# A change to a kernel

A Trainium2 kernel in raw Bass. Each change is traced through the code before it is run; then its result is given, and at the end why.

## The inputs

From the reference program:

~~~python
kernel_name = 'mk_recurrent_d2_jaxref_r8_8e7c6c'
~~~

The reference program's inputs, by name, type and shape:

~~~text
L0_attn_x: float32 [1, 2048, 128]
L0_attn_Wq: float32 [128, 128]
L0_attn_bq: float32 [128]
L0_attn_Wk: float32 [128, 128]
L0_attn_bk: float32 [128]
L0_attn_Wv: float32 [128, 128]
L0_attn_bv: float32 [128]
L0_ffn_Wqkv: float32 [384, 128]
L0_ffn_bqkv: float32 [384]
L0_ffn_Wo: float32 [128, 128]
L0_ffn_bo: float32 [128]
L0_ffn_g1: float32 [128]
L0_ffn_be1: float32 [128]
L0_ffn_g2: float32 [128]
L0_ffn_be2: float32 [128]
L0_ffn_Wg: float32 [8, 128]
L0_ffn_W1: float32 [8, 128, 512]
L0_ffn_b1: float32 [8, 512]
L0_ffn_W2: float32 [8, 512, 128]
L0_ffn_b2: float32 [8, 128]
L1_attn_W_qkv: float32 [128, 384]
L1_attn_W_out: float32 [128, 128]
L1_ffn_g1: float32 [128]
L1_ffn_g2: float32 [128]
L1_ffn_Wq: float32 [128, 128]
L1_ffn_Wkc: float32 [32, 128]
L1_ffn_Wvc: float32 [32, 128]
L1_ffn_Wo: float32 [128, 128]
L1_ffn_Wr: float32 [8, 128]
L1_ffn_expert_bias: float32 [8]
L1_ffn_sW1: float32 [128, 128]
L1_ffn_sW2: float32 [128, 128]
L1_ffn_sW3: float32 [128, 128]
L1_ffn_eW1: float32 [8, 128, 128]
L1_ffn_eW2: float32 [8, 128, 128]
L1_ffn_eW3: float32 [8, 128, 128]
~~~

## The kernel

This version passes the check below. Parts that the changes do not touch are left out, as marked.

~~~python
from contextlib import ExitStack
import concourse.bass as bass
from concourse import mybir
P = 128
T = 2048
NT = T // P
D = 128
F32 = mybir.dt.float32
F32R = mybir.dt.float32r
I32 = mybir.dt.int32
U32 = mybir.dt.uint32
ALU = mybir.AluOpType
ACT = mybir.ActivationFunctionType
AX = mybir.AxisListType
# ... lines 15 to 29 left out
REGION = 23872
HM = 4
DM = D // HM
# ... lines 33 to 49 stand in the diff
NCH = T // CH
FINISH = 3
EARLY = 9
# ... lines 53 to 59 left out
    def take(self, *shape):
        words = 1
        for d in shape:
            words *= d
        assert self.at + words <= self.size, (self.at, words, self.size)
        a = self.tensor[:, self.at:self.at + words]
        self.at += words
        names = "abcd"[:len(shape)]
        if len(shape) == 1:
            return a
        return a.rearrange(f"p ({' '.join(names)}) -> p {' '.join(names)}", **dict(zip(names, shape)))
class Link:
    def __init__(self, engine, sem):
        self.engine, self.sem, self.n = engine, sem, 0
    def mark(self, ins):
        self.n += 1
        ins.then_inc(self.sem, 1)
    def wait(self):
        self.engine.wait_ge(self.sem, self.n)
    def __call__(self, ins):
        self.mark(ins)
        self.wait()
def at(a, i):
    if isinstance(i, int):
# ... lines 84 to 87 left out
def over_tiles(engine, tile, ahead):
    tile(0, 0, first=True, more=ahead < NT)
    tile(1, 1)
    with engine.Fori(1, NT // 2 - 1) as j:
        for parity in range(2):
            tile(j * 2 + parity, parity)
    tile(NT - 2, 0, more=ahead < 2)
    tile(NT - 1, 1, more=False)
def still(i, ahead):
# ... lines 97 to 102 stand in the diff
        found.append((at, at + n))
        at += n
    return found
def bass_recurrent_two_layers(nc, A, out):
    with ExitStack() as ctx:
        def sb(name, shape, dt=F32):
            return ctx.enter_context(nc.sbuf_tensor(name, shape, dt))
        def sem(name):
            return ctx.enter_context(nc.semaphore(name))
        ps = ctx.enter_context(nc.psum_tensor("ps", [P, 8, 512], F32))
# ... lines 113 to 115 left out
        region = Region(sb("region", [P, REGION]), REGION)
# ... lines 117 to 134 left out
        ident = sb("ident", [P, P])
        ones = sb("ones", [P, P])
        before = sb("before", [P, P])
# ... lines 138 to 159 left out
        slot = sb("slot", [P, NT], U32)
# ... lines 161 to 181 left out
        e13 = sb("e13", [P, ES, 2 * D])
# ... lines 183 to 210 left out
        region.reset()
        om = region.take(NT, D)
        qkv = region.take(NT, D + 2 * DM)
# ... lines 214 to 237 stand in the diff
        top1 = region.take(NT, 8)
        topi1 = region.take(NT, 8).bitcast(U32)
        mrow = region.take(NT)
# ... lines 241 to 243 left out
        comb = region.take(NT, ES)
# ... lines 245 to 265 left out
        s_w1 = sem("s_w1")
# ... lines 267 to 272 left out
        cross_ready = sem("cross_ready"); twice_ready = sem("twice_ready"); half_done = sem("half_done"); sums_ready = sem("sums_ready")
        sums_stored = sem("sums_stored"); sums_loaded = sem("sums_loaded")
        nx_ready = sem("nx_ready"); parts_ready = sem("parts_ready"); kv_low_ready = sem("kv_low_ready"); q_low_ready = sem("q_low_ready"); copies_ready = sem("copies_ready")
# ... lines 276 to 283 stand in the diff
        h13_filled = sem("h13_filled"); sg_ready = sem("sg_ready"); h1T_ready = sem("h1T_ready"); e_filled = sem("e_filled")
        e_read = sem("e_read"); acc_ready = sem("acc_ready"); g1_ready = sem("g1_ready"); prod_ready = sem("prod_ready")
# ... lines 286 to 291 left out
        scores_of = lambda i: ps[:, 4 + (2 * (i % 2) if i < small else 0):8, :].rearrange("p b c -> p (b c)")[:, 0:(i + 1) * P]
        prob_flat = prob.rearrange("p a b -> p (a b)")
        prob_of = lambda i: prob_flat[:, i % 4 * (T // 2):][:, 0:(i + 1) * P] if i < small else prob[:, i % 2, 0:(i + 1) * P]
        def bank(n):
            return ps[:, n, :]
# ... lines 297 to 304 left out
        after = {EARLY + 1: [("added", 0), ("added", 1)],
                 EARLY + 2: [("added", 2), ("added", 3), ("scaled", 0), ("scaled", 1)],
                 EARLY + 3: [("inputs", 0), ("inputs", 1), ("scaled", 2), ("scaled", 3)],
                 EARLY + 4: [("inputs", 2), ("inputs", 3), ("gate", 0), ("gate", 1), ("gate", 2), ("gate", 3)],
                 EARLY + 5: [("gated", 0), ("gated", 1), ("gated", 2), ("xn1", 0), ("xn1", 1), ("xn1", 2)],
                 EARLY + 6: [("gated", 3), ("xn1", 3)]}
# ... lines 311 to 327 left out
        def _(sp):
            for g, r in enumerate(each_group):
                sp.dma_start(x[:, r, :], A["x"].rearrange("(t p) d -> p t d", p=P)[:, r, :]).then_inc(s_x[g], 16)
            sp.dma_start(w0[:, :], A["w0"]).then_inc(s_w0, 16)
            sp.dma_start(cols0[:, :], A["cols0"]).then_inc(s_w0, 16)
            sp.dma_start(wgT[:, :], A["wgT"]).then_inc(s_w0, 16)
            sp.dma_start(rows0[:, :], A["rows0"].partition_broadcast(P)).then_inc(s_rows0, 16)
            sp.wait_ge(s_zero, 1)
            sp.dma_start(slots_in.rearrange("(w p) d -> p w d", p=P),
                         zeros[:, :].unsqueeze(1).broadcast_to([P, WINDOWS, D])).then_inc(s_zeroed, 16)
            sp.dma_start(w1[:, :, :], A["w1"]).then_inc(s_wexp, 16)
            sp.dma_start(b1_col[:, :, :], A["b1"]).then_inc(s_wexp, 16)
            sp.dma_start(w2[:, :, :, :], A["w2"]).then_inc(s_wexp, 16)
            sp.dma_start(b2_row[:, :, :], A["b2"].partition_broadcast(P)).then_inc(s_wexp, 16)
            sp.dma_start(wl1[:, :], A["wl1"]).then_inc(s_w1, 16)
            sp.dma_start(rows1[:, :], A["rows1"].partition_broadcast(P)).then_inc(s_w1, 16)
            sp.dma_start(rg1_col[:, :], A["g1c"]).then_inc(s_w1, 16)
            sp.dma_start(e13[:, :, :], A["e13"]).then_inc(s_w1, 16)
            sp.dma_start(e2[:, :, :], A["e2"]).then_inc(s_w1, 16)
            sp.wait_ge(scattered, 16 * NT)
            rin = slots_in.rearrange("(w p) d -> p w d", p=P)
            rout = slots_out.rearrange("(w p) d -> p w d", p=P)
            sp.dma_start(xg[:, :, :], rin[:, 0:GROUP, :]).then_inc(xg_loaded, 16)
            with sp.Fori(1, GROUPS) as i:
                sp.wait_ge(xg_turned, i)
                sp.dma_start(xg[:, :, :], rin[:, bass.ds(i * GROUP, GROUP), :]).then_inc(xg_loaded, 16)
                sp.wait_ge(og_ready, i * GROUP)
                sp.dma_start(rout[:, bass.ds((i - 1) * GROUP, GROUP), :], og[:, :, :]).then_inc(og_stored, 16)
            sp.wait_ge(og_ready, GROUPS * GROUP)
            sp.dma_start(rout[:, (GROUPS - 1) * GROUP:GROUPS * GROUP, :], og[:, :, :]).then_inc(og_stored, 16)
            sp.wait_ge(og_stored, 16 * GROUPS)
            sp.wait_ge(sums_ready, 1)
            sp.dma_start(chunk_sums, kvs).then_inc(sums_stored, 16)
            sp.wait_ge(sums_stored, 16)
            sp.wait_ge(x1_ready, NG)
# ... lines 363 to 368 left out
            for j in range(NCH):
                sp.wait_ge(fin_ready, j + 1)
                sp.dma_start(rows_out[:, j * q_:(j + 1) * q_, :], y[:, j * q_:(j + 1) * q_, :]).then_inc(s_out, 16)
            sp.wait_ge(s_out, 16 * NCH)
        @block.gpsimd
        def _(pool):
# ... lines 375 to 393 left out
            pool.sem_inc(s_const, 1)
# ... lines 395 to 414 left out
            for g, r in enumerate(each_group):
                pool.wait_ge(xn_ready, TG * (g + 1))
                pool.tensor_tensor(y[:, r, :], xn[:, r, :], rows(bo_row, TG), ALU.add).then_inc(y0_ready, 1)
# ... lines 418 to 436 left out
            pool.sem_inc(mask_ready, 1)
# ... lines 438 to 444 left out
            def gather(g):
                for t in range(TG * g, TG * (g + 1)):
                    pool.indirect_dma_start(out=moe[:, t, :], out_offset=None, in_=slots_out[:, :],
                                            in_offset=bass.IndirectOffsetOnAxis(ap=slot[:, t:t + 1], axis=0)).then_inc(gathered[g], 16)
# ... lines 449 to 458 left out
            link(pool.tensor_scalar(msq[:, :], msq[:, :], 1e-6, None, ALU.add))
            pool.tensor_tensor(rstdq[:, :], msq[:, :], mhalf[:, :], ALU.pow).then_inc(rstdq_ready, 1)
            pool.wait_ge(s_w1, 80)
# ... lines 462 to 466 left out
            pool.sem_inc(mask_ready, 1)
            pool.wait_ge(prep_ready, 2)
            def chunk_tiles(i, parity, first=False, more=True):
                if not first:
                    if not isinstance(i, int) or i >= 2:
                        pool.wait_ge(s_done, i - 1)
# ... lines 473 to 478 stand in the diff
                               vsum[:, :, :].rearrange("p t (h d) -> p (t h) d", d=D1),
                               sig[:, :, :].rearrange("p t h -> p (t h)").unsqueeze(2).broadcast_to([P, NT * H1, D1]),
# ... lines 481 to 511 stand in the diff
                pool.wait_ge(xh_ready, j + 1)
                pool.tensor_tensor(xl[:, j, :], xnT[:, CH * j:CH * (j + 1)], xh[:, CH * j:CH * (j + 1)].bitcast(F32),
                                   ALU.subtract).then_inc(xl_ready, 1)
        @block.vector
        def _(dve):
            link = Link(dve, dve_step)
            def variances(n, g, src):
                for t in range(TG * g, TG * (g + 1)):
                    link.mark(dve.bn_stats(stats[:, t, :], src[:, t, :]))
# ... lines 521 to 523 left out
            def normalise(n, g, src, dst, ready=None):
                dve.wait_ge(var_ready[n], TG * (g + 1))
                dve.wait_ge(rstd_ready[n], g + 1)
                for t in range(TG * g, TG * (g + 1)):
                    ins = dve.tensor_scalar(dst[:, t, :], src[:, t, :], mv[:, t, 0:1], rstd[:, t:t + 1],
                                            ALU.subtract, ALU.mult)
                    if ready is None:
                        link.mark(ins)
# ... lines 532 to 547 left out
            def residual(g):
# ... lines 549 to 551 left out
                dve.tensor_tensor(y[:, each_group[g], :], bank(k % 2).rearrange("p (t d) -> p t d", t=TG),
                                  y[:, each_group[g], :], ALU.add).then_inc(d_drained, 1)
                dve.wait_ge(d_drained, k + 1)
                variances(1, g, y)
            def norm(g):
# ... lines 557 to 559 left out
                dve.tensor_tensor(y[:, r, :], y[:, r, :], rows(be1_row, TG), ALU.add).then_inc(y_ready, TG)
# ... lines 561 to 572 left out
            def places(_):
# ... lines 574 to 581 left out
                dve.sem_inc(d_drained, 1)
# ... lines 583 to 591 left out
                dve.tensor_copy(slot[:, :], slot_f[:, :]).then_inc(slot_ready, 1)
# ... lines 593 to 602 left out
            def attention_out(i):
# ... lines 604 to 607 left out
                dve.scalar_tensor_tensor(out=s0[:, i, :], in0=bank(k % 2)[:, 0:D], scalar=rinv[:, i:i + 1], in1=bv_row,
                                         op0=ALU.mult, op1=ALU.add).then_inc(d_drained, 1)
# ... lines 610 to 646 left out
            def gate_inputs(g):
# ... lines 648 to 650 left out
                dve.tensor_tensor(moe[:, r, :], moe[:, r, :], rows(be2_row, TG), ALU.add).then_inc(z_ready, 1)
            def gated(g):
# ... lines 653 to 656 left out
                dve.tensor_tensor(x[:, r, :], x[:, r, :], moe[:, r, :], ALU.add).then_inc(x1_ready, 1)
# ... lines 658 to 670 left out
            dve.tensor_tensor(xcum[:, :], xcum[:, :], xsum[:, :], ALU.subtract).then_inc(xsum_ready, 1)
# ... lines 672 to 682 left out
            dve.sem_inc(prep_ready, 1)
            def chunk_scores(i, parity):
# ... lines 685 to 694 left out
                dve.tensor_reduce(mx1[:, :], sm[:, parity, :, :], AX.X, ALU.max).then_inc(mx1_ready, 1)
                dve.wait_ge(mx1_ready, i + 1)
                dve.tensor_tensor(sm[:, parity, :, :], sm[:, parity, :, :], mx1[:, :].unsqueeze(2).broadcast_to([P, H1, CS]),
                                  ALU.subtract).then_inc(sm_ready, 1)
            def chunk_out(i, parity):
# ... lines 700 to 704 left out
                for r, pv in halves:
                    dve.reciprocal(rs1[r, :].rearrange("p (n c) -> p n c", c=2), pv[:, :, 2 * D1:VP]).then_inc(rs1_ready, 1)
# ... lines 707 to 712 left out
            dve.sem_inc(pv_free, 4)
            def cross_scores():
# ... lines 715 to 721 left out
                dve.tensor_reduce(sig[:, :, :].rearrange("p t h -> p (t h)"), ksum[:, :, :].rearrange("p t (h d) -> p (t h) d", d=D1),
                                  AX.X, ALU.add).then_inc(crs_ready, 1)
            def cross_weights():
                dve.wait_ge(sigexp_ready, 1)
                link(dve.tensor_scalar(sig[:, :, :], sig[:, :, :], 2.0, 2.0, ALU.mult, ALU.add))
                dve.reciprocal(sig[:, :, :], sig[:, :, :]).then_inc(cross_ready, 1)
            def chunk_step(i, parity, first=False, more=True):
                chunk_scores(i, parity)
                if isinstance(i, int) and i == 1:
                    cross_scores()
                if isinstance(i, int) and i == NT - 2:
                    cross_weights()
                if not isinstance(i, int) or i >= 2:
# ... lines 735 to 740 left out
            for g in range(4):
                dve.tensor_tensor(o1[:, 4 * g:4 * g + 4, :], o1[:, 4 * g:4 * g + 4, :], vsum[:, 4 * g:4 * g + 4, :],
                                  ALU.add).then_inc(o1_ready, 4)
            for g in range(4):
                drain(D_FILLS["o1T"] + g, q1T[:, 512 * g:512 * (g + 1)])
            dve.wait_ge(o1_ready, NT)
            dve.sem_inc(chunks_done, 1)
            dve.wait_ge(qkv_ready, NT)
# ... lines 749 to 763 stand in the diff
                dve.wait_ge(d_filled, k + 1)
                dve.tensor_copy(kr[0:M_ROWS, 512 * g:512 * (g + 1)], bank(k % 2)[0:M_ROWS, :]).then_inc(d_drained, 1)
            MSTEPS = 3
            def maximum(i, u):
                dve.wait_ge(mx_filled, i * MU + u + 1)
                dve.tensor_reduce(mxp[:, u // HM, u % HM:u % HM + 1], bank(u % 2), AX.X, ALU.max).then_inc(mx_read, 1)
            def cut_maximum(i, parity):
                high, low = (qtile2[:, parity, :, R_ROWS + n] for n in range(2))
                dve.wait_ge(mx_read, i * MU + MU)
                dve.wait_ge(tile_ready, i + 1)
                dve.tensor_reduce(negm[:, :], mxp[:, :, :], AX.X, ALU.max, negate=True).then_inc(m_step, 1)
                dve.wait_ge(m_step, i * MSTEPS + 1)
# ... lines 776 to 795 stand in the diff
            for u in range(MU):
                maximum(0, u)
            cut_maximum(0, 0)
            for u in range(NT - MAX_START):
                maximum(1, u)
            def shared_tile(i, parity, first=False, more=True):
                for t in range(NT):
                    n, u = maximum_at(i, t)
                    if still(n, 0):
# ... lines 805 to 815 stand in the diff
                drain(D_FILLS["omT"] + g, xnT[:, 512 * g:512 * (g + 1)])
            nx2 = om
            for g in range(NG + 1):
                if g < NG:
# ... lines 820 to 822 left out
                    dve.tensor_tensor(xn[:, r, :], bank(k % 2).rearrange("p (t d) -> p t d", t=TG), xn[:, r, :],
                                      ALU.add).then_inc(d_drained, 1)
# ... lines 825 to 835 left out
            dve.tensor_tensor(lg1[:, :, :], bank(k % 2)[:, 0:NT * E1].rearrange("p (t e) -> p t e", t=NT),
                              eb_row.unsqueeze(1).broadcast_to([P, NT, E1]), ALU.add).then_inc(d_drained, 1)
# ... lines 838 to 840 left out
            dve.tensor_tensor(lg1[:, :, :], lg1[:, :, :], wide(mrow[:, :]), ALU.subtract).then_inc(rx_ready, 1)
# ... lines 842 to 851 left out
            dve.tensor_tensor(w12[:, 1, :], top1[:, :, 1], top1[:, :, 0], ALU.subtract).then_inc(rx_ready, 1)
# ... lines 853 to 872 left out
            def add_expert(j, e):
# ... lines 874 to 876 left out
                for t in range(q_):
# ... lines 878 to 881 left out
                    dve.scalar_tensor_tensor(out=a_, in0=bank(4 + e % 2)[:, t * P:(t + 1) * P], scalar=c_, in1=a_,
                                             op0=ALU.mult, op1=ALU.add).then_inc(e_read, 1)
            def finish(j):
# ... lines 885 to 888 left out
                dve.tensor_tensor(y[:, some, :], y[:, some, :], x[:, some, :], ALU.add).then_inc(fin_ready, 1)
            def mixture(j):
# ... lines 891 to 897 left out
                dve.wait_ge(e_read, (j + 1) * ES * (CH // P))
                dve.sem_inc(acc_ready, 1)
# ... lines 900 to 904 left out
        def _(act):
# ... lines 906 to 908 left out
            def projected(n):
                for g in range(4):
                    k = A_FILLS["proj"] + 4 * n + g
                    act.wait_ge(a_filled, k + 1)
                    if n < 3:
                        act.activation(dst[n][:, 512 * g:512 * (g + 1)], bank(2 + k % 2), ACT.Identity,
                                       bias=cols0[:, n:n + 1], scale=1.0).then_inc(a_drained, 1)
                    else:
                        act.activation(v[:, 4 * g:4 * g + 4, :].rearrange("p t d -> p (t d)"), bank(2 + k % 2),
                                       ACT.Copy).then_inc(a_drained, 1)
            def normalise(n, g, src, dst, ready):
                act.wait_ge(rstd_ready[n], g + 1)
                for t in range(TG * g, TG * (g + 1)):
                    act.activation(dst[:, t, :], src[:, t, :], ACT.Identity, bias=shift[:, t:t + 1],
                                   scale=rstd[:, t:t + 1]).then_inc(ready, 1)
# ... lines 924 to 940 left out
            def turned(i, blocks):
                for b in blocks:
# ... lines 943 to 945 left out
                    act.activation(probT[:, k % 2, 0:n], bank(2 + k % 2)[:, 0:n], ACT.Copy).then_inc(a_drained, 1)
# ... lines 947 to 962 left out
            with act.Fori(0, GROUPS) as i:
                for b in range(GROUP):
                    act.wait_ge(h_done, i * GROUP + b + 1)
                    act.activation(hb[:, b, :], bank(2 + b), ACT.Copy).then_inc(hb_ready, 1)
# ... lines 967 to 979 left out
            for g in range(4):
                act.wait_ge(d_drained, D_FILLS["xn1T"] + g + 1)
                act.activation(xtwice[:, n * g:n * (g + 1), :, :],
                               xnT[:, 512 * g:512 * (g + 1)].rearrange("p (n s) -> p n s", s=CS).unsqueeze(2).broadcast_to([P, n, 2, CS]),
                               ACT.Copy).then_inc(twice_ready, 1)
# ... lines 985 to 990 left out
            for g in range(4):
                k = A_FILLS["q1"] + g
                act.wait_ge(a_filled, k + 1)
                act.activation(q1T[:, 512 * g:512 * (g + 1)], bank(2 + k % 2), ACT.Copy).then_inc(a_drained, 1)
            act.wait_ge(a_drained, A_FILLS["q1"] + 4)
            act.sem_inc(prep_ready, 1)
            k = A_FILLS["sums"]
            act.wait_ge(a_filled, k + 1)
            act.activation(kvs, bank(2 + k % 2)[0:NC, 0:2 * D], ACT.Copy).then_inc(sums_ready, 1)
            act.wait_ge(sums_ready, 1)
            act.sem_inc(a_drained, 1)
            def chunk_exponents(i, parity):
                act.wait_ge(sm_ready, i + 1)
                if not isinstance(i, int) or i >= 2:
                    act.wait_ge(p_turned, i - 1)
                act.activation(pe1[:, parity, :, :], sm[:, parity, :, :], ACT.Exp, scale=SC1).then_inc(p_ready, 1)
            def chunk_turned(i):
                act.wait_ge(p_turned, i + 1)
                act.activation(p1T[:, :, :], ps[:, 2:4, :].rearrange("p b (n c) -> p (b n) c", c=P), ACT.Copy).then_inc(pT_ready, 1)
            def chunk_step(i, parity, first=False, more=True):
                if isinstance(i, int) and i == NT - 2:
                    act.wait_ge(crs_ready, 1)
                    act.activation(sig[:, :, :], sig[:, :, :], ACT.Exp, scale=-SC1).then_inc(sigexp_ready, 1)
# ... lines 1014 to 1019 stand in the diff
            for g in range(8):
                k = A_FILLS["qkv"] + g
                act.wait_ge(a_filled, k + 1)
                for t in (2 * g, 2 * g + 1):
                    ins = act.activation(qkv[:, t, :], bank(2 + k % 2)[:, (D + 2 * DM) * (t % 2):(D + 2 * DM) * (t % 2 + 1)],
                                         ACT.Copy, scale=rstdq[:, t:t + 1])
                    ins.then_inc(qkv_ready, 1)
                act.wait_ge(qkv_ready, 2 * g + 2)
                act.sem_inc(a_drained, 1)
            act.wait_ge(parts_ready, 1)
            act.activation(ka[:, :, 2 * DM:3 * DM], ka[:, :, 0:DM], ACT.Copy).then_inc(act_step, 1)
            act.activation(qa[:, :, :, DM:2 * DM], qa[:, :, :, 0:DM], ACT.Copy).then_inc(act_step, 1)
            act.wait_ge(act_step, 2)
            act.sem_inc(copies_ready, 1)
            for g in range(4):
# ... lines 1035 to 1037 left out
                act.activation(s0[:, 4 * g:4 * g + 4, :].rearrange("p t d -> p (t d)"), bank(2 + k % 2), ACT.Copy).then_inc(a_drained, 1)
            def queries(i, parity, first=False):
                act.wait_ge(q_turned, i + 1)
                if not first:
                    act.wait_ge(mx_filled, (i - 1) * MU)
                act.activation(qm[0:R_ROWS, parity, :], bank(7)[0:R_ROWS, :], ACT.Copy).then_inc(qm_ready, 1)
# ... lines 1044 to 1077 stand in the diff
            act.wait_ge(rx_ready, 1)
            act.activation(rw[:, :, :], lg1[:, :, :], ACT.Exp).then_inc(rexp_ready, 1)
            act.wait_ge(rx_ready, 2)
            act.activation(w12[:, 1, :], w12[:, 1, :], ACT.Exp).then_inc(rexp_ready, 1)
            def finish(j):
                some = slice(j * (CH // P), (j + 1) * (CH // P)) if isinstance(j, int) else bass.ds(j * (CH // P), CH // P)
                act.wait_ge(acc_ready, j + 1)
                act.activation(y[:, some, :], xn[:, some, :], ACT.Silu).then_inc(g1_ready, 1)
            def gates(j):
                for e in range(ES):
                    n_ = j * ES + e
                    act.wait_ge(h13_filled, n_ + 1)
                    if e >= 2 or not isinstance(j, int):
                        act.wait_ge(h1T_ready, n_ - 1 + (e == 0))
                    act.activation(sg[:, e % 2, :], bank(2 * (e % 2)), ACT.Silu).then_inc(sg_ready, 1)
                    if e == FINISH and not isinstance(j, int):
# ... lines 1094 to 1099 left out
        def _(pe):
# ... lines 1101 to 1150 left out
            def ranks(_):
# ... lines 1152 to 1155 left out
                pe.matmul(o[:, NT * E0:2 * NT * E0], ones[:, :], oh, start=True, stop=True).then_inc(d_filled, 1)
# ... lines 1157 to 1179 left out
            def weigh(i, b, k, o):
                pe.wait_ge(a_drained, k + 1)
                for j in range(b, min(b + 4, i + 1)):
                    ins = pe.matmul(o[:, 0:D], probT[:, k % 2, P * (j - b):P * (j - b + 1)], v[:, j, :],
                                    start=(j == 0), stop=(j == i))
                if b + 4 > i:
                    ins.then_inc(d_filled, 1)
            def values(i):
                o = d_fill(attention_fill["values", i])
                last = None
                for b in range(0, i + 1, 4):
# ... lines 1191 to 1193 left out
                    last = (b, k)
# ... lines 1195 to 1248 left out
            pe.wait_ge(s_w1, 80)
# ... lines 1250 to 1271 left out
            pe.matmul(a_fill(A_FILLS["sums"])[0:NC, 0:2 * D], xcum[:, :], wl1[:, D:3 * D], start=True, stop=True).then_inc(a_filled, 1)
            pe.wait_ge(a_drained, A_FILLS["sums"] + 1)
# ... lines 1274 to 1322 left out
            W3 = D + 2 * DM
            pe.wait_ge(wmq_ready, 1)
            for g in range(8):
                o = a_fill(A_FILLS["qkv"] + g)
                for t in range(2 * g, 2 * g + 2):
                    ins = pe.matmul(o[:, W3 * (t % 2):W3 * (t % 2 + 1)], xnT[:, P * t:P * (t + 1)], wmq, start=True, stop=True)
# ... lines 1329 to 1338 left out
            pe.wait_ge(kv_low_ready, 1)
            for g in range(4):
                o = d_fill(D_FILLS["kaT"] + g)
                for t in range(4):
                    ins = pe.transpose(o[0:M_ROWS, P * t:P * (t + 1)], ka[:, 4 * g + t, :], ident[:, :])
                ins.then_inc(d_filled, 1)
            pe.wait_ge(d_drained, D_FILLS["kaT"] + 4)
            pe.wait_ge(a_drained, A_FILLS["s1"] + 4)
# ... lines 1347 to 1359 stand in the diff
            def maximum(i, u, parity, first=False):
                h, c = u // HM, u % HM * 512
                if u == 0:
                    pe.wait_ge(qm_ready, i + 1)
                if not (first and u < 2):
                    pe.wait_ge(mx_read, i * MU + u - 1)
                pe.matmul(bank(u % 2), qm[0:R_ROWS, parity, h * P:(h + 1) * P], kr[0:R_ROWS, c:c + 512],
                          start=True, stop=True).then_inc(mx_filled, 1)
# ... lines 1368 to 1401 stand in the diff
            turn_queries(1, 1, first=True)
            for u in range(MU):
                maximum(0, u, 0, first=True)
            turn_maxima(0, 0)
            for u in range(NT - MAX_START):
                maximum(1, u, 1)
            def shared_tile(i, parity, first=False, more=True):
                for t in range(NT):
                    scores_t(i, t, parity, first)
# ... lines 1411 to 1431 stand in the diff
                pe.wait_ge(d_drained, D_FILLS["omT"] + g + 1)
                for t in range(4 * g, 4 * g + 4):
# ... lines 1434 to 1442 left out
            def hidden(j, e):
                n_ = j * ES + e
                if e >= 2 or not isinstance(j, int):
# ... lines 1446 to 1448 left out
                high = xh[:, j * CH:(j + 1) * CH] if isinstance(j, int) else xh[:, bass.ds(j * CH, CH)]
                for w in range(2):
                    c = slice(w * D, (w + 1) * D)
                    o = bank(2 * (e % 2) + w)
                    pe.matmul(o, eh[e][:, c], high, start=True, stop=False)
# ... lines 1454 to 1471 left out
            pe.wait_ge(el_ready, ES)
# ... lines 1473 to 1475 left out
def layouts(np, i):
# ... lines 1477 to 1479 left out
    return dict(
# ... lines 1481 to 1493 left out
        e13=c(np.concatenate([np.concatenate([a["L1_ffn_eW1"], a["L1_ffn_sW1"][None]]),
# ... lines 1495 to 1509 left out
~~~

## The check

Each version is built for the chip and then run in the instruction-level simulator with its race detector on. The run must end, and the outputs must be finite and agree with the reference within bounds. A version can fail by a data race, a semaphore race, a deadlock, NaN or inf, wrong values, a read of memory that it has not written, or a refusal by the build. The simulator fills memory that was never written with NaN and refuses most reads of bytes that still belong to an earlier tile.

## Change 1, to the kernel above

~~~diff
--- before.py
+++ after.py
@@ -33,17 +33,22 @@
 SCM = float(DM) ** -0.5
 R_ROWS = 3 * DM
 M_ROWS = R_ROWS + 2
-VW = 3 * DM
-KIND = "pdpwpdpdpdpwpdpw"
-CUT = [t for t in range(NT) if KIND[t] != "w"]
-CUT_D = [t for t in range(NT) if KIND[t] == "d"]
-CUT_P = [t for t in range(NT) if KIND[t] == "p"]
-RING = 4
-LAG = 3
+PAIRS = NT // 2
+HELD = 4
+PARTS = 3
+ROUNDS = [(0, 1, 2), (3, 4, 5), (6, 7, 8), (9, 10, 11), (12, 13, 14), (15,)]
+PIECES = [(0, 1), (2, 3, 4), (5, 6, 7), (8, 9, 10), (11, 12, 13), (14, 15)]
+NR = len(ROUNDS)
+POOL_PIECES = NR - 1
+SUM_RING = 3
+ROUND_SLOT = (6, 9, 12, 15, 18, 19)
 MU = HM * T // 512
-MAX_START = 12
-QUERY_SLOT = 9
+MAX_START = 9
+QUERY_SLOT = 4
 TURN_SLOT = 13
+ROWS_SLOT = 7
+OUT_SLOT = 8
+SUM_PAIR = 2
 E1 = 8
 ES = E1 + 1
 CH = 512
@@ -97,6 +102,12 @@
     return not isinstance(i, int) or i + ahead < NT
 def maximum_at(i, t):
     return (i + 2, t - MAX_START) if t >= MAX_START else (i + 1, t + NT - MAX_START)
+def round_of(t):
+    return [r for r, tiles in enumerate(ROUNDS) if t in tiles][0]
+def piece_of(t):
+    return [p for p, tiles in enumerate(PIECES) if t in tiles][0]
+def rounds_at(slot):
+    return [r for r in range(NR) if slot == ROUND_SLOT[r]]
 def cuts(sizes):
     at, found = 0, []
     for n in sizes:
@@ -214,24 +225,20 @@
         qa = region.take(NT, HM, R_ROWS)
         ka = region.take(NT, M_ROWS)
         qtile2 = region.take(2, HM, M_ROWS)
-        v1 = region.take(NT, DM + 1)
-        pm = region.take(RING, HM * P)
+        pm = region.take(HELD, 2 * HM * P)
+        sp = region.take(SUM_RING, HM * P)
         mxp = region.take(HM, MU // HM)
         negm = region.take(HM)
         oT = region.take(HM * P)
         ol = region.take(HM, DM)
         rsm = region.take(HM)
-        qm = sb("qm", [P, 2, HM * P], F32R)
-        qr = sb("qr", [P, 2, HM * P], F32R)
+        qmr = sb("qmr", [P, 4, HM * P], F32R)
+        qm, qr = qmr[:, 0:2, :], qmr[:, 2:4, :]
         kr = sb("kr", [P, T], F32R)
-        vr = sb("vr", [P, NT, VW], F32R)
-        ph = sb("ph", [P, RING, HM * P], F32R)
-        pl = sb("pl", [P, RING, HM * P], F32R)
-        xh, xl = kr, ph
-        pl_, qm_, vr_, qr_ = (a[:, :, :].rearrange("p a b -> p (a b)") for a in (pl, qm, vr, qr))
-        eh = [pl_[:, 2 * D * e:2 * D * (e + 1)] for e in range(RING * HM * P // (2 * D))] + [qm_[:, 0:2 * D]]
-        el = [vr_[:, 2 * D * e:2 * D * (e + 1)] for e in range(NT * VW // (2 * D))]
-        el += [qr_[:, 2 * D * e:2 * D * (e + 1)] for e in range(ES - len(el))]
+        ehl = sb("ehl", [P, 2 * ES, 2 * D], F32R)
+        xh, xl = kr, qmr
+        eh = [ehl[:, e, :] for e in range(ES)]
+        el = [ehl[:, ES + e, :] for e in range(ES)]
         region.reset(NT * D)
         lg1 = region.take(NT, E1)
         rw = region.take(NT, E1)
@@ -276,8 +283,8 @@
         chunks_done = sem("chunks_done"); wmq_ready = sem("wmq_ready"); rstdq_ready = sem("rstdq_ready"); qkv_ready = sem("qkv_ready")
         mx_filled = sem("mx_filled"); mx_read = sem("mx_read"); m_turned = sem("m_turned")
         tile_ready = sem("tile_ready"); q_turned = sem("q_turned"); qm_ready = sem("qm_ready")
-        ph_ready = sem("ph_ready"); pl_ready = sem("pl_ready"); pl2_ready = sem("pl2_ready"); oT_ready = sem("oT_ready"); o_turned = sem("o_turned")
-        mr_ready = sem("mr_ready"); st_filled = sem("st_filled"); p_whole = sem("p_whole"); pm_used = sem("pm_used")
+        sum_step = sem("sum_step"); sum_ready = sem("sum_ready"); last_sum_ready = sem("last_sum_ready"); oT_ready = sem("oT_ready"); o_turned = sem("o_turned")
+        mr_ready = sem("mr_ready"); st_filled = sem("st_filled"); p_whole = sem("p_whole"); round_done = sem("round_done")
         om_read = sem("om_read"); m_step = sem("m_step")
         eh_ready = sem("eh_ready"); el_ready = sem("el_ready"); xh_ready = sem("xh_ready"); xl_ready = sem("xl_ready")
         rx_ready = sem("rx_ready"); rexp_ready = sem("rexp_ready");
@@ -473,6 +480,9 @@
                 pool.tensor_copy(at(qtile, parity), q1T[:, bass.ds(i * P, P)]).then_inc(qtile_ready, 1)
                 pool.tensor_copy(ktile[:, parity, :, :, :], k4[:, bass.ds(i * 2, 2), :, :]).then_inc(qtile_ready, 1)
             over_tiles(pool, chunk_tiles, 1)
+            for e in range(ES):
+                pool.wait_ge(eh_ready, e + 1)
+                pool.tensor_tensor(el[e], e13[:, e, :], eh[e].bitcast(F32), ALU.subtract).then_inc(el_ready, 1)
             pool.wait_ge(cross_ready, 1)
             pool.wait_ge(sums_loaded, 64)
             pool.tensor_tensor(vsum[:, :, :].rearrange("p t (h d) -> p (t h) d", d=D1),
@@ -481,31 +491,35 @@
                                ALU.mult).then_inc(cross_ready, 1)
             pool.wait_ge(chunks_done, 1)
             link(pool.memset(ka[:, :, R_ROWS:M_ROWS], 1.0))
-            link(pool.memset(vr[:, :, DM:DM + 1].bitcast(F32), 1.0))
-            link(pool.memset(vr[:, :, 2 * DM + 1:VW].bitcast(F32), 0.0))
-            link(pool.memset(v1[:, :, DM:DM + 1], 1.0))
             pool.sem_inc(copies_ready, 1)
             def query_tile(i, parity, first=False):
                 if not first:
                     pool.wait_ge(m_turned, i - 1)
                 pool.tensor_copy(qtile2[:, parity, :, 0:R_ROWS], at(qa, i)).then_inc(tile_ready, 1)
+            def whole_sum(i, p, first):
+                tiles = PIECES[p]
+                o = sp[:, p % SUM_RING, :]
+                held = lambda t: pm[:, t // 2 % HELD, t % 2 * HM * P:(t % 2 + 1) * HM * P]
+                if not (first and p < SUM_RING):
+                    pool.wait_ge(round_done, i * NR + p - SUM_RING + 1)
+                pool.wait_ge(p_whole, i * PAIRS + tiles[1] // 2 + 1)
+                ins = pool.tensor_tensor(o, held(tiles[0]), held(tiles[1]), ALU.add)
+                if len(tiles) == 3:
+                    ins.then_inc(sum_step, 1)
+                    pool.wait_ge(sum_step, i * (POOL_PIECES - 1) + p)
+                    pool.wait_ge(p_whole, i * PAIRS + tiles[2] // 2 + 1)
+                    ins = pool.tensor_tensor(o, o, held(tiles[2]), ALU.add)
+                ins.then_inc(sum_ready, 1)
             pool.wait_ge(copies_ready, 2)
             pool.wait_ge(q_low_ready, 1)
             query_tile(0, 0, first=True)
             query_tile(1, 1, first=True)
             def shared_tile(i, parity, first=False, more=True):
-                for t in range(NT):
-                    if t == 1 and more:
-                        query_tile(i + 2, parity)
-                    if t in CUT_P:
-                        pool.wait_ge(p_whole, i * NT + t + 1)
-                        pool.wait_ge(ph_ready, i * len(CUT) + CUT.index(t) + 1)
-                        pool.tensor_tensor(pl[:, t % RING, :], pm[:, t % RING, :], ph[:, t % RING, :].bitcast(F32),
-                                           ALU.subtract).then_inc(pl2_ready, 1)
+                if more:
+                    query_tile(i + 2, parity)
+                for p in range(POOL_PIECES):
+                    whole_sum(i, p, first)
             over_tiles(pool, shared_tile, 2)
-            for e in range(ES):
-                pool.wait_ge(eh_ready, e + 1)
-                pool.tensor_tensor(el[e], e13[:, e, :], eh[e].bitcast(F32), ALU.subtract).then_inc(el_ready, 1)
             for g in range(NG):
                 inverse_root(4, g, 1e-6)
             for j in range(NCH):
@@ -749,15 +763,10 @@
             W3 = D + 2 * DM
             qv = qkv[:, :, 0:D].rearrange("p t (h d) -> p t h d", h=HM)
             kv = qkv[:, :, D:D + DM]
-            vv = qkv[:, :, D + DM:W3]
             link.mark(dve.tensor_copy(ka[:, :, 0:DM].bitcast(F32R), kv))
-            link.mark(dve.tensor_copy(vr[:, :, 0:DM], vv))
-            link.mark(dve.tensor_copy(v1[:, :, 0:DM], vv))
             link(dve.tensor_copy(qa[:, :, :, 0:DM].bitcast(F32R), qv))
             dve.sem_inc(parts_ready, 1)
-            link.mark(dve.tensor_tensor(ka[:, :, DM:2 * DM].bitcast(F32R), kv, ka[:, :, 0:DM], ALU.subtract))
-            link(dve.tensor_tensor(vr[:, :, DM + 1:2 * DM + 1], vv, vr[:, :, 0:DM].bitcast(F32), ALU.subtract))
-            dve.sem_inc(kv_low_ready, 1)
+            dve.tensor_tensor(ka[:, :, DM:2 * DM].bitcast(F32R), kv, ka[:, :, 0:DM], ALU.subtract).then_inc(kv_low_ready, 1)
             dve.tensor_tensor(qa[:, :, :, 2 * DM:3 * DM].bitcast(F32R), qv, qa[:, :, :, 0:DM], ALU.subtract).then_inc(q_low_ready, 1)
             for g in range(4):
                 k = D_FILLS["kaT"] + g
@@ -776,20 +785,19 @@
                 dve.tensor_copy(high.bitcast(F32R), negm[:, :]).then_inc(m_step, 1)
                 dve.wait_ge(m_step, i * MSTEPS + 2)
                 dve.tensor_tensor(low.bitcast(F32R), negm[:, :], high, ALU.subtract).then_inc(m_step, 1)
-            def low_parts(i, t):
-                dve.wait_ge(p_whole, i * NT + t + 1)
-                dve.wait_ge(ph_ready, i * len(CUT) + CUT.index(t) + 1)
-                dve.tensor_tensor(pl[:, t % RING, :], pm[:, t % RING, :], ph[:, t % RING, :].bitcast(F32),
-                                  ALU.subtract).then_inc(pl_ready, 1)
-            OSTEPS = 4
+            def last_sum(i):
+                dve.wait_ge(round_done, i * NR + NR - SUM_RING)
+                dve.wait_ge(p_whole, i * PAIRS + PAIRS)
+                dve.tensor_tensor(sp[:, (NR - 1) % SUM_RING, :], pm[:, (PAIRS - 1) % HELD, 0:HM * P],
+                                  pm[:, (PAIRS - 1) % HELD, HM * P:2 * HM * P], ALU.add).then_inc(last_sum_ready, 1)
+            OSTEPS = 3
             def shared_out(i):
                 dve.wait_ge(o_turned, i + 1)
-                o4 = bank(7)[:, 0:HM * VW].rearrange("p (h c) -> p h c", h=HM)
-                dve.reciprocal(rsm[:, :], o4[:, :, DM]).then_inc(om_read, 1)
-                dve.tensor_copy(ol[:, :, :], o4[:, :, DM + 1:2 * DM + 1]).then_inc(om_read, 1)
+                o4 = bank(7).rearrange("p (h c) -> p h c", h=HM)
+                parts = o4[:, :, 0:PARTS * DM].rearrange("p h (g d) -> p h d g", g=PARTS)
+                dve.reciprocal(rsm[:, :], o4[:, :, PARTS * DM]).then_inc(om_read, 1)
+                dve.tensor_reduce(ol[:, :, :], parts, AX.X, ALU.add).then_inc(om_read, 1)
                 dve.wait_ge(om_read, OSTEPS * i + 2)
-                dve.tensor_tensor(ol[:, :, :], ol[:, :, :], o4[:, :, 0:DM], ALU.add).then_inc(om_read, 1)
-                dve.wait_ge(om_read, OSTEPS * i + 3)
                 dst = at(om, i).rearrange("p (h d) -> p h d", h=HM)
                 dve.tensor_tensor(dst, ol[:, :, :], rsm[:, :].unsqueeze(2).broadcast_to([P, HM, DM]), ALU.mult).then_inc(om_read, 1)
             dve.wait_ge(copies_ready, 2)
@@ -805,11 +813,12 @@
                         maximum(n, u)
                         if u == MU - 1:
                             cut_maximum(n, 1 - parity)
-                    if t == LAG + 1 and not first:
+                    if t == 1 and not first:
+                        last_sum(i - 1)
+                    if t == OUT_SLOT and not first:
                         shared_out(i - 1)
-                    if t in CUT_D:
-                        low_parts(i, t)
             over_tiles(dve, shared_tile, 1)
+            last_sum(NT - 1)
             shared_out(NT - 1)
             dve.wait_ge(om_read, OSTEPS * NT)
             for g in range(4):
@@ -1014,6 +1023,10 @@
                 chunk_exponents(i, parity)
                 if not first:
                     chunk_turned(i - 1)
+                if isinstance(i, int) and i == 1:
+                    act.wait_ge(s_w1, 80)
+                    for e in range(ES):
+                        act.activation(eh[e], e13[:, e, :], ACT.Copy).then_inc(eh_ready, 1)
             over_tiles(act, chunk_step, 1)
             chunk_turned(NT - 1)
             act.wait_ge(rstdq_ready, 1)
@@ -1044,34 +1057,40 @@
             def maxima(i, parity):
                 act.wait_ge(m_turned, i + 1)
                 act.activation(qr[0:M_ROWS, parity, :], bank(7)[0:M_ROWS, :], ACT.Copy).then_inc(mr_ready, 1)
-            def probabilities(i, t, first):
-                act.wait_ge(st_filled, i * NT + t + 1)
-                if not (first and t < RING):
-                    act.wait_ge(pm_used, i * NT + t - RING + 1)
-                act.activation(pm[:, t % RING, :], bank(2 + t % RING), ACT.Exp, scale=SCM).then_inc(p_whole, 1)
-                if t in CUT:
-                    act.activation(ph[:, t % RING, :], bank(2 + t % RING), ACT.Exp, scale=SCM).then_inc(ph_ready, 1)
+            def probabilities(i, k, first):
+                act.wait_ge(st_filled, i * PAIRS + k + 1)
+                if k >= HELD:
+                    last = 2 * (k - HELD) + 1
+                    act.wait_ge(round_done, i * NR + round_of(last) + 1)
+                    act.wait_ge(sum_ready, i * POOL_PIECES + piece_of(last) + 1)
+                elif not first:
+                    last = 2 * (k + PAIRS - HELD) + 1
+                    act.wait_ge(round_done, (i - 1) * NR + round_of(last) + 1)
+                    if piece_of(last) < POOL_PIECES:
+                        act.wait_ge(sum_ready, (i - 1) * POOL_PIECES + piece_of(last) + 1)
+                    else:
+                        act.wait_ge(last_sum_ready, i)
+                b = 2 + 2 * (k % 2)
+                act.activation(pm[:, k % HELD, :], ps[:, b:b + 2, :].rearrange("p b c -> p (b c)"), ACT.Exp, scale=SCM).then_inc(p_whole, 1)
             def sums(i):
-                act.wait_ge(pm_used, i * NT + NT)
+                act.wait_ge(round_done, i * NR + NR)
                 if not isinstance(i, int) or i > 0:
                     act.wait_ge(o_turned, i)
-                act.activation(oT[0:VW, :], bank(6)[0:VW, :], ACT.Copy).then_inc(oT_ready, 1)
+                act.activation(oT[:, :], bank(6), ACT.Copy).then_inc(oT_ready, 1)
             queries(0, 0, first=True)
             queries(1, 1, first=True)
             maxima(0, 0)
             def shared_tile(i, parity, first=False, more=True):
-                for t in range(NT):
-                    probabilities(i, t, first)
-                    if t == QUERY_SLOT and still(i, 2):
+                for k in range(PAIRS):
+                    if k == SUM_PAIR and not first:
+                        sums(i - 1)
+                    if k == QUERY_SLOT // 2 and still(i, 2):
                         queries(i + 2, parity)
-                    if t == LAG - 1 and not first:
-                        sums(i - 1)
-                    if t == TURN_SLOT and more:
+                    probabilities(i, k, first)
+                    if k == TURN_SLOT // 2 and more:
                         maxima(i + 1, 1 - parity)
             over_tiles(act, shared_tile, 1)
             sums(NT - 1)
-            for e in range(ES):
-                act.activation(eh[e], e13[:, e, :], ACT.Copy).then_inc(eh_ready, 1)
             for j in range(NCH):
                 act.wait_ge(d_drained, D_FILLS["nx2T"] + j + 1)
                 act.activation(xh[:, CH * j:CH * (j + 1)], xnT[:, CH * j:CH * (j + 1)], ACT.Copy).then_inc(xh_ready, 1)
@@ -1347,13 +1366,16 @@
             def turn_queries(i, parity, first=False):
                 pe.wait_ge(tile_ready, i + 1)
                 if not first:
-                    pe.wait_ge(om_read, 4 * (i - 2))
+                    pe.wait_ge(mr_ready, i)
                 for h in range(HM):
                     ins = pe.transpose(bank(7)[0:R_ROWS, P * h:P * (h + 1)], qtile2[:, parity, h, 0:R_ROWS], ident[:, :])
                 ins.then_inc(q_turned, 1)
             def turn_maxima(i, parity):
                 pe.wait_ge(m_step, 3 * i + 3)
-                pe.wait_ge(qm_ready, min(i + 2, NT) if isinstance(i, int) else i + 2)
+                if not isinstance(i, int) or i > 1:
+                    pe.wait_ge(om_read, 3 * (i - 1))
+                else:
+                    pe.wait_ge(qm_ready, 2 + i)
                 for h in range(HM):
                     ins = pe.transpose(bank(7)[0:M_ROWS, P * h:P * (h + 1)], qtile2[:, parity, h, :], ident[:, :])
                 ins.then_inc(m_turned, 1)
@@ -1368,34 +1390,35 @@
             def scores_t(i, t, parity, first):
                 if t == 0:
                     pe.wait_ge(mr_ready, i + 1)
-                if not (first and t < RING):
-                    pe.wait_ge(p_whole, i * NT + t - RING + 1)
-                    pe.wait_ge(ph_ready, i * len(CUT) + len([c for c in CUT if c <= t - RING])
-                               if t >= RING else i * len(CUT) - len([c for c in CUT if c > NT + t - RING]))
-                pe.matmul(bank(2 + t % RING), kr[0:M_ROWS, t * P:(t + 1) * P], qr[0:M_ROWS, parity, :],
-                          start=True, stop=True).then_inc(st_filled, 1)
-            def weigh_t(i, t, first):
-                if t == 0 and not first:
+                k = t // 2
+                if t % 2 == 0 and not (first and k < 2):
+                    pe.wait_ge(p_whole, i * PAIRS + k - 1)
+                ins = pe.matmul(bank(2 + t % 4), kr[0:M_ROWS, t * P:(t + 1) * P], qr[0:M_ROWS, parity, :],
+                                start=True, stop=True)
+                if t % 2 == 1:
+                    ins.then_inc(st_filled, 1)
+            def weigh(i, r, first):
+                if r == 0 and not first:
                     pe.wait_ge(oT_ready, i)
-                if KIND[t] == "w":
-                    pe.wait_ge(p_whole, i * NT + t + 1)
-                    ins = pe.matmul(bank(6)[0:DM + 1, :], v1[:, t, :], pm[:, t % RING, :], start=False, stop=(t == NT - 1),
-                                    skip_group_check=True)
+                for t in ROUNDS[r]:
+                    g = t % PARTS
+                    pe.wait_ge(p_whole, i * PAIRS + t // 2 + 1)
+                    pe.matmul(bank(6)[DM * g:DM * (g + 1), :], qkv[:, t, D + DM:D + 2 * DM],
+                              pm[:, t // 2 % HELD, t % 2 * HM * P:(t % 2 + 1) * HM * P],
+                              start=(t < PARTS), stop=(t + PARTS >= NT), skip_group_check=True)
+                if r < POOL_PIECES:
+                    pe.wait_ge(sum_ready, i * POOL_PIECES + r + 1)
                 else:
-                    pe.wait_ge(ph_ready, i * len(CUT) + CUT.index(t) + 1)
-                    pe.matmul(bank(6)[0:VW, :], vr[:, t, :], ph[:, t % RING, :], start=(t == 0), stop=False, skip_group_check=True)
-                    if KIND[t] == "p":
-                        pe.wait_ge(pl2_ready, i * len(CUT_P) + CUT_P.index(t) + 1)
-                    else:
-                        pe.wait_ge(pl_ready, i * len(CUT_D) + CUT_D.index(t) + 1)
-                    ins = pe.matmul(bank(6)[0:VW, :], vr[:, t, :], pl[:, t % RING, :], start=False, stop=(t == NT - 1),
-                                    skip_group_check=True)
-                ins.then_inc(pm_used, 1)
+                    pe.wait_ge(last_sum_ready, i + 1)
+                pe.matmul(bank(6)[DM * PARTS:P, :], ones[:, 0:DM], sp[:, r % SUM_RING, :], start=(r == 0), stop=(r == NR - 1),
+                          skip_group_check=True).then_inc(round_done, 1)
             def turn_rows(i):
                 pe.wait_ge(oT_ready, i + 1)
-                pe.wait_ge(mr_ready, min(i + 2, NT) if isinstance(i, int) else i + 2)
+                if isinstance(i, int) and i == NT - 1:
+                    pe.wait_ge(om_read, 3 * (NT - 1))
+                pe.wait_ge(qm_ready, min(i + 4, NT) if isinstance(i, int) else i + 4)
                 for h in range(HM):
-                    ins = pe.transpose(bank(7)[:, h * VW:(h + 1) * VW], oT[0:VW, h * P:(h + 1) * P], ident[0:VW, 0:VW])
+                    ins = pe.transpose(bank(7)[:, h * P:(h + 1) * P], oT[:, h * P:(h + 1) * P], ident[:, :])
                 ins.then_inc(o_turned, 1)
             turn_queries(0, 0, first=True)
             pe.wait_ge(qm_ready, 1)
@@ -1411,21 +1434,23 @@
                     n, u = maximum_at(i, t)
                     if still(n, 0):
                         maximum(n, u, parity if t >= MAX_START else 1 - parity)
-                    if t == LAG and not first:
+                    if t == ROWS_SLOT and not first:
                         turn_rows(i - 1)
                     if t == QUERY_SLOT and still(i, 2):
                         turn_queries(i + 2, parity, first)
                     if t == TURN_SLOT and more:
                         turn_maxima(i + 1, 1 - parity)
-                    if t >= LAG:
-                        weigh_t(i, t - LAG, first)
-                    elif not first:
-                        weigh_t(i - 1, NT + t - LAG, False)
+                    for r in rounds_at(t):
+                        weigh(i, r, first)
+                    if not first:
+                        for r in rounds_at(NT + t):
+                            weigh(i - 1, r, False)
             over_tiles(pe, shared_tile, 1)
-            for t in range(NT - LAG, NT):
-                weigh_t(NT - 1, t, False)
+            for r in range(NR):
+                if not any(r in rounds_at(t) for t in range(NT)):
+                    weigh(NT - 1, r, False)
             turn_rows(NT - 1)
-            pe.wait_ge(om_read, 4 * NT)
+            pe.wait_ge(om_read, 3 * NT)
             turn1(D_FILLS["omT"], om, None, 0)
             for g in range(4):
                 o = d_fill(D_FILLS["mo"] + g)
~~~

### Trace

1. Hunks in order.
 - Constants: the KIND/CUT/RING/LAG scheme becomes PAIRS=8, HELD=4, PARTS=3, ROUNDS, PIECES, ROUND_SLOT, MAX_START=9, QUERY_SLOT=4, ROWS_SLOT=7, OUT_SLOT=8.
 - Helpers: `round_of`, `piece_of`, `rounds_at`.
 - Buffers: v1, vr, ph, pl go; pm grows, `sp` arrives; qm and qr become halves of qmr; ehl holds eh and el; xl aliases qmr.
 - Semaphores: ph/pl/pm_used go; sum_step, sum_ready, last_sum_ready, round_done arrive.
 - Pool: el moved earlier; memsets dropped; `whole_sum` added.
 - DVE: vr/v1 copies dropped; `last_sum`; OSTEPS 4 to 3.
 - ACT: eh moved into chunk step 1; paired exponents; sums and queries reordered.
 - PE: waits of `turn_queries`, `turn_maxima` and `turn_rows` changed; `weigh` by rounds into bank 6.

2. Space. Region words: om 2048, qkv 3072, qa 6144, ka 1568, qtile2 784, pm 4096, sp 1536, mxp 16, negm 4, oT 512, ol 128, rsm 4. The total is 19912, below `REGION = 23872`. Outside the region, qm+qr+kr+vr+ph+pl was 38 KiB per partition; qmr+kr+ehl is 8+8+18 = 34 KiB. The name `sp` is also the parameter of the sync function, which is local there. Space closes.

3. Are the quadrants of bank 6 legal? The value matmuls write partitions 32g to 32g+31 for g = 0, 1, 2, and the sums of `ones[:, 0:DM]` write 96 to 127. The Trainium skill's PSUM page says a first matmul clears the written bits per bank and 32-partition quadrant. `start=(t < PARTS)` gives one start per value quadrant (t=0, 1, 2), and `start=(r == 0)` one for the fourth. Nothing clears another group's bits. Both operands are plain F32.

4. Is pm reused too early? For k=4, last=1, so ACT waits for round 0 and piece 0; pair 0 holds tiles 0 and 1, which belong to both. For k=6, last=5: round 1, piece 2. In the next tile k=0 has last=9: round 3, piece 3. For k=3 last=15: round 5 and `act.wait_ge(last_sum_ready, i)`. Rounds and pieces are consumed in order, so the last tile covers the pair. The three-slot ring `sp` is held too: piece 3 in tile 0 waits `round_done` 1, and `last_sum(i)` waits i*6+3, which is round 2, the previous user of slot 2.

5. Is the DVE count right? `shared_out` increments om_read by reciprocal, reduce and multiply, so three per tile, matching `OSTEPS = 3`, `3 * (i - 1)` and `3 * NT`. The reduce has one PSUM input.

6. Does tile 0 run on PE? The preamble does turn_queries(0), turn_queries(1), `turn_maxima(0, 0)`, and ACT's `maxima(0, 0)` brings mr_ready to 1.
 - t=0: `pe.wait_ge(mr_ready, 1)` is met. Pairs 0 and 1 are unguarded as first.
 - t=4: scores wait p_whole 1, met; then `turn_queries(2, 0, True)` skips its bank wait. Bank 7 was last read by maxima(0), which scores at t=0 already waited for.
 - ACT at k=2 runs queries(2) before probabilities(0, 2); q_turned 3 needs only PE's t=4. It closes.
 - Rounds 0 to 3 fall at slots 6, 9, 12, 15. Round 2 needs tile 8, pair 4, which needs round 0 and piece 0; both are available.
 - t=13: turn_maxima(1) waits `qm_ready` 3, given by queries(2), and m_step 6, given by cut_maximum(1) at DVE's t=8. ACT's k=6 then runs maxima(1): mr_ready becomes 2, m_turned is 2.

7. Tile 1 on PE, `first=False`.
 - t=0: mr_ready 2 and p_whole 7 are met.
 - t=2: p_whole 8 is pair 7 of tile 0, which needs round 2 and piece 2. Round 4 of tile 0 then runs.
 - t=3: round 5 of tile 0 needs last_sum_ready 1; DVE issues last_sum(0) at its t=1, whose wait of round_done 3 is met.
 - t=4: scores wait p_whole 9, pair 0 of tile 1, which needs round_done 4 and sum_ready 4, both available. Then `if t == QUERY_SLOT and still(i, 2): turn_queries(i + 2, parity, first)` calls turn_queries with i=3.

8. What does that call wait for? Its new line is `pe.wait_ge(mr_ready, i)` with the callee's i, which is 3. The question is who supplies the third increment. The printed increment of mr_ready is in `maxima`, one per call. The calls so far are maxima(0) and maxima(1), so the value is 2. The third is maxima(2), called by ACT in tile 1 at k = 13//2 = 6.

9. Can ACT reach maxima(2) independently? It begins with `act.wait_ge(m_turned, i + 1)`, that is 3. m_turned is raised only by PE's `turn_maxima`, and turn_maxima(2) stands in PE's tile 1 at TURN_SLOT = 13. PE is halted at t=4 in its own stream, nine slots before. Moreover ACT stops earlier still: at k=2 its queries(3) waits `q_turned` 4, which the halted transposes would give. So PE waits for ACT, and ACT waits for PE. No other schedule helps, because each engine's wait order is fixed in its stream.

10. Could the count be off because mr_ready carries an extra increment? `scores_t` at t=0 waits `mr_ready, i + 1` for tile i, which matches one per maxima with maxima(i) last. In tile i at slot 4 the value is i+1, while the call demands i+2. Every non-first tile would disagree by one. An increment in a left-out line would also make the printed scores wait too weak, and no printed line shows one.

11. Remaining places, briefly. `turn_rows(i-1)` in tile i waits qm_ready i+3, which is queries(i+2), consistent with its slot 7 after slot 4. `turn_maxima(i+1)` waits om_read 3*i, which is shared_out(i-1), at DVE slot 8; consistent. eh is written in ACT's chunk step after `s_w1` 80, and Pool waits eh_ready per expert. xl over qmr is written after the last om work through xh_ready.

12. Weighing. Buffer reuse, PSUM quadrants and the round counts hold in the trace. The wait in `turn_queries` cannot be met in tile 1 on any schedule, as its only source lies behind it on the same PE stream. The forecast is that the run stops with PE at mr_ready 3 and the other engines behind it, a deadlock.

Verdict before the run: it deadlocks (chance of passing: 3 in 100).

### Result

The version deadlocked.

~~~text
DeadlockException: Deadlock detected!
simulate(): machine quiescent with 26 timeline(s) still parked — deadlock:
  core 0 I-110: parked on SemWait { wait: SyncWait { sync_type: semaphore, id: 153, ant_name: Some("fin_ready"), wait_mode: sem_ge_imm, wait_value: Some(1), wait_reg: None }, receive_overhead_ns: 0 }
  core 0 I-2174: parked on SemWait { wait: SyncWait { sync_type: semaphore, id: 191, ant_name: Some("mx_filled"), wait_mode: sem_ge_imm, wait_value: Some(45), wait_reg: None }, receive_overhead_ns: 7 }
  core 0 I-3702: parked on SemWait { wait: SyncWait { sync_type: semaphore, id: 195, ant_name: Some("q_turned"), wait_mode: sem_ge_imm, wait_value: Some(4), wait_reg: None }, receive_overhead_ns: 4 }
  core 0 I-540: parked on SemWait { wait: SyncWait { sync_type: semaphore, id: 204, ant_name: Some("p_whole"), wait_mode: sem_ge_imm, wait_value: Some(11), wait_reg: None }, receive_overhead_ns: 35 }
  core 0 I-6046: parked on SemWait { wait: SyncWait { sync_type: semaphore, id: 202, ant_name: Some("mr_ready"), wait_mode: sem_ge_imm, wait_value: Some(3), wait_reg: None }, receive_overhead_ns: 29 }
[cut]
~~~

## Trying a fix

Steps 8 and 9 found it: PE is parked on mr_ready 3 from turn_queries(3), ACT on q_turned 4. The mx_filled 45 and p_whole 11 waits follow. Bank 7's previous reader is maxima(i - 2), whose increment gives i - 1; the changed line asks for i.

~~~diff
--- before.py
+++ after.py
@@ -1367,5 +1367,5 @@
                 pe.wait_ge(tile_ready, i + 1)
                 if not first:
-                    pe.wait_ge(mr_ready, i)
+                    pe.wait_ge(mr_ready, i - 1)
                 for h in range(HM):
                     ins = pe.transpose(bank(7)[0:R_ROWS, P * h:P * (h + 1)], qtile2[:, parity, h, 0:R_ROWS], ident[:, :])
~~~

In tile 1 the wait becomes 2, which maxima(1) supplied in tile 0; in every later tile that makes the call it equals the count already required at t=0. It still protects bank 7 from its last reader. The om_read, qm_ready, round and ring counts close over a steady tile and at the tail. The remaining risk is a race or wrong values after tile 1, which the stopped run never reached, perhaps in a left-out line. Chance of passing: 85 in 100.

The patched version passed the check.

The pass confirms that all tiles drain with `mr_ready, i - 1`, and that no second fault lay behind the first within this check; the patched version was not run on a chip. The patch cures the fault and gives up no part of the change. It adds no order either: `scores_t` at t=0 of the calling tile already waits for that same count. No other printed wait needs mending.

## Why change 1 failed

An engine cannot wait for an increment whose own cause stands later in that engine's stream. The rule comes from the code: each engine takes its waits in stream order.

Before the change, `pe.wait_ge(om_read, 4 * (i - 2))` protected these lines. It asked for `shared_out(i - 3)`, the previous reader of bank 7 in the old slot order, which needed nothing behind the call on PE.

A chip would hang too: the cycle is in the instruction streams, and the Trainium skill's page on debugging hangs names unsatisfiable semaphore waits as a usual cause. Not run on a chip.

The trace in hindsight. Steps 7 to 9 decided it, and they hold.

Step 10 is false in "Every non-first tile would disagree by one": `still(i, 2)` makes no call in tiles 14 and 15, so tiles 1 to 13 would disagree.

Step 10 also reasons about left-out lines that might raise `mr_ready`; the parked wait settles that doubt. The failing run stopped before the later tiles, so it did not test their buffer and quadrant checks, but the patched version ran through them and passed.

To carry over. When a wait in a software-pipelined loop is moved to another semaphore, recount its value with the callee's own index (here the caller's i+2). Then check that the increment it needs does not depend on a later instruction of the same engine.
